# A change to a kernel

A Trainium2 kernel in raw Bass. Each change is traced through the code before it is run; then its result is given, and at the end why.

## The inputs

From the reference program:

~~~python
kernel_name = 'mk_flamingo_gated_d2_seqx_r8_46d15c'
~~~

The reference program's inputs, by name, type and shape:

~~~text
x: float32 [2, 256, 128]
ctx_1024: float32 [2, 512, 128]
mask_1x1xSxS2_bk0: bool [1, 1, 256, 512]
mask_BxSxS2_bk1: bool [2, 256, 512]
g_xattn: float32 [2]
g_ffn: float32 [2]
L0_xattn_Wq: float32 [128, 128]
L0_xattn_bq: float32 [128]
L0_xattn_Wk: float32 [128, 128]
L0_xattn_bk: float32 [128]
L0_xattn_Wv: float32 [128, 128]
L0_xattn_bv: float32 [128]
L0_xattn_Wo: float32 [128, 128]
L0_xattn_bo: float32 [128]
L0_ffn_weight: float32 [128, 128]
L1_xattn_W_Q: float32 [1024, 128]
L1_xattn_b_Q: float32 [1024]
L1_xattn_W_K: float32 [1024, 128]
L1_xattn_b_K: float32 [1024]
L1_xattn_W_V: float32 [1024, 128]
L1_xattn_b_V: float32 [1024]
L1_xattn_W_out: float32 [128, 1024]
L1_xattn_b_out: float32 [128]
L1_ffn_Wg: float32 [128, 32]
L1_ffn_W1: float32 [32, 128, 64]
L1_ffn_W2: float32 [32, 64, 128]
L1_ffn_W3: float32 [32, 128, 64]
L1_ffn_Ws1: float32 [128, 128]
L1_ffn_Ws2: float32 [128, 128]
L1_ffn_Ws3: float32 [128, 128]
~~~

## The kernel

This version passes the check below. Parts that the changes do not touch are left out, as marked.

~~~python
import concourse.bass as bass
from concourse import mybir
from contextlib import ExitStack
F32 = mybir.dt.float32
F32R = mybir.dt.float32r
BF16 = mybir.dt.bfloat16
U8 = mybir.dt.uint8
ALU = mybir.AluOpType
ACT = mybir.ActivationFunctionType
X = mybir.AxisListType.X
P = 128
B, SQ, SK = 2, 256, 512
TOK = B * SQ
NT = TOK // P
NC = B * SK // P
# ... lines 16 to 21 stand in the diff
PAIRS = EXPERTS // 2
HALVES = PAIRS + 1
LEAD = 6
NS, NP, NCOL = 3, 6, 8
NV = 4
class Block:
    def __init__(self, m, layer, b, g, first):
        self.m, self.layer, self.b, self.g, self.first = m, layer, b, g, first
        self.heads, self.width, self.depth = ((4, 32, 8), (2, 64, 64))[layer]
        self.groups = (4, 8)[layer]
        self.units = self.heads * NQ
        self.end = first + self.units
        last = layer == 1 and b == B - 1 and g == self.groups - 1
        self.mix_at = (self.end + 1, self.end + (1 if last else (2, 3)[layer]))
        self.copy_at = self.mix_at[1] + (2 if layer == 1 and not last else 1)
        self.out_at = self.copy_at + 1
def make_blocks():
    blocks, first = [], 0
    for layer in range(2):
        for b in range(B):
            for g in range((4, 8)[layer]):
                blocks.append(Block(len(blocks), layer, b, g, first))
                first = blocks[-1].end
    return blocks
# ... lines 46 to 63 stand in the diff
            plan.setdefault(Y_DONE[0, b] + o, []).append(job)
    after = {}
    for o, name in ((4, "ln"), (6, "logits"), (11, "rank"), (13, "turn_gate")):
        for b in range(B):
            job = (name, 3, b) if name == "ln" else (name, b)
            (after if b else plan).setdefault(Y_DONE[1, b] + o, []).append(job)
    order = before + [j for t in sorted(plan) for j in plan[t]] + [j for o in sorted(after) for j in after[o]]
    number = {j: n for n, j in enumerate(order)}
# ... lines 72 to 78 left out
    for j in order:
        if j[0] in ("k", "q"):
            count += 2 if j[0] == "q" and BLOCKS[j[1]].layer == 1 else 1
            highs[j] = count
    return before, plan, after, number, place, highs
BEFORE, PLAN, AFTER, NUMBER, PLACE, HIGHS = make_plan()
MORE_ON_ACT = (36, 46, 48, 68, 70, 78, 80, 102, 110, 112)
SPREAD_STEP = 8
SPREAD_AT = [BLOCKS[12].first + 1 + 4 * i for i in range(EXPERTS // SPREAD_STEP)]
def on_act(u):
    return u % 2 == 1 or u in MORE_ON_ACT
def unit(u):
    k = [k for k in BLOCKS if k.first <= u < k.end][0]
    return (k, *divmod(u - k.first, NQ))
def build(nc, a, out):
    ctx = ExitStack()
    with ctx:
        def sb(name, shape, dt=F32):
            return ctx.enter_context(nc.sbuf_tensor(name, shape, dt))
        def sem(name):
            return ctx.enter_context(nc.semaphore(name))
        bank = [ctx.enter_context(nc.psum_tensor(f"bank{i}", [P, 512], F32)) for i in range(8)]
        score_bank = bank[0:2]
        turn_bank = bank[2:4]
        mix_bank, y_bank = bank[4], bank[7]
        job_banks = bank[5:7]
# ... lines 105 to 124 stand in the diff
        probs = sb("probs", [P, NP, SK])
        neg_max = sb("neg_max", [P, NCOL])
        sums = sb("sums", [P, NCOL])
        rsum = sb("rsum", [P, NCOL])
        probsT = sb("probsT", [P, 2, 4, NK, SQ])
        mixT = sb("mixT", [P, 2, SQ])
        val = sb("val", [P, NV, NK, P])
# ... lines 132 to 142 stand in the diff
        bo0 = sb("bo0", [P, P])
        m0_u8 = sb("m0_u8", [P, NQ, SK], U8)
# ... lines 145 to 154 stand in the diff
        mask1 = sb("mask1", [P, B, NQ, SK], BF16)
        k1_high = sb("k1_high", [P, 2, SK], F32R)
        k1_both = sb("k1_both", [P, 2, 2, SK], F32R)
        q1_both = sb("q1_both", [P, 2, 2, SQ], F32R)
        q1_high = sb("q1_high", [P, 2, 2, SQ], F32R)
        fw = sb("fw", [P, P])
# ... lines 161 to 164 left out
        xh = sb("xh", [P, NQ, P])
        xq = sb("xq", [P, NQ, P])
        xqT = sb("xqT", [P, SQ])
        qs = sb("qs", [P, 3, NQ])
# ... lines 169 to 174 stand in the diff
        ex = sb("ex", [P, NQ, EXPERTS])
        sc = sb("sc", [P, NQ, EXPERTS])
        top8 = sb("top8", [P, NQ, 8])
        above = sb("above", [P, NQ, EXPERTS])
# ... lines 179 to 182 left out
        sel_b = sb("sel_b", [P, NT, EXPERTS], BF16)
        kept = sb("kept", [P, NQ, EXPERTS])
        wgt = sb("wgt", [P, NQ, 2, EXPERTS])
        ones32 = sb("ones32", [P, EXPERTS])
        ones_b = sb("ones_b", [P, P], BF16)
        before_b = sb("before_b", [P, P], BF16)
        gate_hi = sb("gate_hi", [2 * EXPERTS, SQ], F32R)
# ... lines 190 to 209 stand in the diff
        rstd_ready = sem("rstd_ready")
        minus_ready = sem("minus_ready")
        xn_ready = sem("xn_ready")
# ... lines 213 to 222 left out
        job_done = sem("job_done")
# ... lines 224 to 229 left out
        q0_ready = sem("q0_ready")
# ... lines 231 to 240 left out
        g_ready = sem("g_ready")
        silu_ready = sem("silu_ready")
        prod_ready = sem("prod_ready")
# ... lines 244 to 299 stand in the diff
                             x_sb[:, NQ * b:NQ * b + NQ, :]).then_inc(stored, 16)
# ... lines 301 to 342 stand in the diff
                cols = slice(ts[0], ts[-1] + 1)
                pool.tensor_tensor(rstd[:, cols], veps[:, cols], neg_half[:, cols], ALU.pow).then_inc(rstd_ready, 1)
            def norm(u):
                pool.wait_ge(recipped, u + 1)
                p = probs[:, u % NP, :]
                pool.tensor_scalar(p, p, rsum[:, u % NCOL:u % NCOL + 1], 1.0, ALU.mult, ALU.mult).then_inc(normed, 1)
            def q_stack(m):
                pool.wait_ge(*freed(("q", m)))
                if m >= 2:
                    pool.wait_ge(scored, BLOCKS[m - 2].end)
# ... lines 353 to 368 stand in the diff
                    if t == Y_DONE[0, b] + 15:
                        rstd_of(2, b)
                if t == Y_DONE[1, 0] + 2:
                    rstd_of(3, 0)
                if t >= 12 and t % 2 == 0 and t < 12 + 2 * B * NQ:
                    pool.wait_ge(ld["m1"], 16)
                    b, i = divmod((t - 12) // 2, NQ)
                    pool.tensor_scalar(mask1[:, b, i, :], m1_u8[:, b, i, :], -FAR, 0.0, ALU.mult,
                                       ALU.add).then_inc(mask_ready[1], 1)
                if t == TOTAL // 2 + 8:
                    pool.wait_ge(normed, t + LEAD - 2)
                    publish_late(pool.memset(ones32[:, :], 1.0))
                    publish_late(pool.memset(ones_b[:, :], 1.0))
                    publish_late(pool.affine_select(out=before_b[:, :], in_=ones_b[:, :], compare_op=ALU.is_gt,
                                                    fill=0.0, base=0, pattern=[[1, P]], channel_multiplier=-1))
                    publish_late(pool.memset(gateT[64:P, :].bitcast(F32), 0.0))
# ... lines 385 to 395 stand in the diff
                    act.wait_ge(turned, u - NP + 1)
                if u >= NCOL:
                    act.wait_ge(recipped, u - NCOL + 1)
                c = u % NCOL
                act.activation(probs[:, u % NP, :], masked[:, u % NS, :], ACT.Exp, scale=-1.0,
                               bias=neg_max[:, c:c + 1], accum_out=sums[:, c:c + 1]).then_inc(exped, 1)
            def copy_turned(u):
# ... lines 403 to 406 left out
                act.activation(probsT[:, k.m % 2, h, :, qt * P:qt * P + P],
                               turn_bank[u % 2][:, :].rearrange("p (k q) -> p k q", q=P),
                               ACT.Copy).then_inc(copied[u % 2], 1)
            def mix_copy(k):
# ... lines 411 to 413 left out
                act.activation(mixT[:, k.m % 2, :], mix_bank[:, 0:SQ], ACT.Copy).then_inc(mix_copied, 1)
            def job(j):
                name, n = j[0], NUMBER[j]
                if name in ("v", "ffn", "rank"):
# ... lines 418 to 428 stand in the diff
                    if k.layer == 0:
                        high, sign, bias = ((high_q, lo_q, minus_bq0), (high_k, lo_k, minus_bk0))[name == "k"]
                        if k.m == 0:
                            act.wait_ge(minus_ready, 2)
                        else:
                            act.wait_ge(*freed((name, k.m - 1)))
                        act.activation(high[:, :], job_bank[:, 0:cols], ACT.Identity, bias=bias[:, row],
# ... lines 436 to 442 stand in the diff
                    if name == "k":
                        act.activation(k1_high[:, i, :], job_bank[:, :], ACT.Identity, bias=bias[:, row]).then_inc(high_ready, 1)
                        act.wait_ge(high_ready, HIGHS[j])
                        for h in range(2):
                            act.activation(k1_both[own[1 - h], i, h, :], k1_high[own[h], i, :], ACT.Copy).then_inc(cross_ready, 1)
                    else:
                        for h in range(2):
                            act.activation(q1_high[own[h], i, h, :], job_bank[own[h], 0:cols], ACT.Identity,
                                           bias=bias[own[h], row]).then_inc(high_ready, 1)
                elif name == "ln":
                    ts = ln_tiles(*j[1:])
                    act.activation(xnT[:, j[1] % 3, ts[0] * P:(ts[-1] + 1) * P], job_bank[:, 0:len(ts) * P],
                                   ACT.Copy).then_inc(free, 1)
                elif name == "rotate":
                    act.activation(xh[:, :, :].rearrange("p t c -> p (t c)"), job_bank[:, 0:SQ], ACT.Copy).then_inc(free, 1)
                elif name == "turn_fw":
                    act.activation(fwT[:, :], job_bank[:, 0:P], ACT.Copy).then_inc(free, 1)
                elif name == "turn_xq":
                    act.activation(xqT[:, :], job_bank[:, 0:SQ], ACT.Copy).then_inc(free, 1)
                elif name == "logits":
                    act.wait_ge(lmax_ready, j[1] + 1)
                    for t in range(NQ):
                        ins = act.activation(ex[:, t, :], job_bank[:, t * EXPERTS:(t + 1) * EXPERTS], ACT.Exp,
                                             bias=lg[:, t:t + 1], accum_out=ls[:, t:t + 1])
                        ins.then_inc(*((free, 1) if t == NQ - 1 else (half_done, 1)))
# ... lines 468 to 479 stand in the diff
                    if t == k.copy_at:
                        mix_copy(k)
                for j in PLAN.get(t - 1, ()):
# ... lines 483 to 487 left out
            for t in range(-LEAD, EXPERTS_AT):
                attend(t)
                if t in SPREAD_AT:
                    e = SPREAD_AT.index(t) * SPREAD_STEP
                    for half in range(2):
                        rows, c = slice(EXPERTS * half, EXPERTS * (half + 1)), EXPERTS * half + e
                        act.activation(spread[rows, e:e + SPREAD_STEP, :],
                                       ident[rows, c:c + SPREAD_STEP].unsqueeze(2).to_broadcast([EXPERTS, SPREAD_STEP, HID]),
                                       ACT.Copy).then_inc(spread_ready, 1)
# ... lines 497 to 509 left out
        def _(dve):
            steps = [0]
            def step(ins):
                steps[0] += 1
                ins.then_inc(dve_step, 1)
                dve.wait_ge(dve_step, steps[0])
            def steps_of(instructions):
                for ins in instructions:
                    steps[0] += 1
                    ins.then_inc(dve_step, 1)
                dve.wait_ge(dve_step, steps[0])
            def ln_stats(n, b):
                ts = ln_tiles(n, b)
                steps_of([dve.bn_stats(stats[:, t, :], x_sb[:, t, :]) for t in ts])
                steps_of([dve.bn_aggr(mv[:, t, :], stats[:, t, :]) for t in ts])
                cols = slice(ts[0], ts[-1] + 1)
                dve.tensor_scalar(veps[:, cols], mv[:, cols, 1], LN_EPS, None, ALU.add).then_inc(var_ready, 1)
            def ln_norm(n, b):
                dve.wait_ge(rstd_ready, LN[n, b] + 1)
                for t in ln_tiles(n, b):
                    dve.tensor_scalar(xn[:, t, :], x_sb[:, t, :], mv[:, t, 0:1], rstd[:, t:t + 1],
                                      ALU.subtract, ALU.mult).then_inc(xn_ready, 1)
# ... lines 532 to 563 left out
            def job(j):
                name, n = j[0], NUMBER[j]
                job_bank, free = job_banks[PLACE[j][0]], job_free[PLACE[j][0]]
                if name == "v":
# ... lines 568 to 571 left out
                    if k.layer == 0:
                        dst = val[:, k.m % NV, :, :].rearrange("p k (j c) -> p k j c", c=32)[:, :, :, 0:8]
                        src = job_bank[:, :].rearrange("p (k j c) -> p k j c", j=4, c=32)[:, :, :, 0:8]
                        bias = bv0[:, 32 * k.g:32 * k.g + 32].rearrange("p (j c) -> p j c", c=8).unsqueeze(1)\
# ... lines 576 to 633 left out
            def ternary(part):
                if part == 0:
                    dve.wait_ge(ld["fw"], 16)
                    step(dve.tensor_reduce(fcol[:, 0:1], fw[:, :], X, ALU.add, apply_absolute_value=True))
                    step(dve.tensor_scalar(fcol[:, 1:2], fcol[:, 0:1], 1.0 / P, 1e-5, ALU.mult, ALU.max))
                    step(dve.reciprocal(fcol[:, 2:3], fcol[:, 1:2]))
                elif part == 1:
                    step(dve.tensor_scalar(fq[:, :], fw[:, :], fcol[:, 2:3], None, ALU.mult))
                    steps_of([dve.tensor_scalar(fs[:, 0, :], fq[:, :], 0.5, None, ALU.is_gt),
                              dve.tensor_scalar(fs[:, 1, :], fq[:, :], -0.5, None, ALU.is_lt)])
                elif part == 2:
                    step(dve.tensor_tensor(fs[:, 0, :], fs[:, 0, :], fs[:, 1, :], ALU.subtract))
                    step(dve.scalar_tensor_tensor(out=fs[:, 1, :], in0=fs[:, 0, :], scalar=fcol[:, 1:2], in1=fw[:, :],
                                                  op0=ALU.mult, op1=ALU.subtract))
                    dve.tensor_tensor(fq[:, :], fw[:, :], fs[:, 1, :], ALU.add).then_inc(fw_ready, 1)
            def feed_forward(b, o):
# ... lines 650 to 659 left out
                if o == 14:
                    j = ("ffn", b)
                    n = NUMBER[j]
                    job_bank, free = job_banks[PLACE[j][0]], job_free[PLACE[j][0]]
                    dve.wait_ge(job_done, n + 1)
                    x = x_sb[:, NQ * b:NQ * b + NQ, :]
                    dve.scalar_tensor_tensor(out=x, in0=job_bank[:, 0:SQ].rearrange("p (t c) -> p t c", c=P),
                                             scalar=tanh_g[:, 2:3], in1=x, op0=ALU.mult, op1=ALU.add).then_inc(free, 1)
                    dve.wait_ge(*freed(("ffn", b)))
# ... lines 669 to 672 left out
            def router(b, o):
# ... lines 674 to 680 left out
                if o == 7 - b:
                    dve.wait_ge(job_done, NUMBER["logits", b] + 1)
                    job_bank = job_banks[PLACE["logits", b][0]]
                    logits = job_bank[:, 0:NQ * EXPERTS].rearrange("p (t e) -> p t e", e=EXPERTS)
                    dve.tensor_reduce(lg[:, :], logits, X, ALU.max, negate=True).then_inc(lmax_ready, 1)
                if o == 8:
                    dve.wait_ge(late_ready, 7)
                    dve.wait_ge(*freed(("logits", b)))
# ... lines 689 to 697 left out
                if o == 10:
                    steps_of([dve.tensor_tensor_scan(run[:, t, :], ones32[:, :], equal[:, t, :], 0.0, ALU.mult, ALU.add)
                              for t in range(NQ)])
                    step(dve.tensor_tensor(run[:, :, :], run[:, :, :], room[:, :].unsqueeze(2).to_broadcast([P, NQ, EXPERTS]), ALU.is_le))
                    step(dve.tensor_tensor(run[:, :, :], run[:, :, :], equal[:, :, :], ALU.mult))
                    step(dve.tensor_tensor(sel[:, :, :], run[:, :, :], above[:, :, :], ALU.add))
                    dve.tensor_copy(sel_b[:, NQ * b:NQ * b + NQ, :], sel[:, :, :]).then_inc(sel_ready, 1)
                if o == 12:
                    j = ("rank", b)
                    n = NUMBER[j]
                    job_bank, free = job_banks[PLACE[j][0]], job_free[PLACE[j][0]]
                    dve.wait_ge(job_done, n + 1)
                    rank = job_bank[:, 0:NQ * EXPERTS].rearrange("p (t e) -> p t e", e=EXPERTS)
                    dve.scalar_tensor_tensor(out=kept[:, :, :], in0=rank, scalar=float(CAP), in1=sel[:, :, :],
                                             op0=ALU.is_lt, op1=ALU.mult).then_inc(free, 1)
                    dve.wait_ge(*freed(("rank", b)))
                    for i in range(2):
                        dve.tensor_tensor(wgt[:, :, i, :], kept[:, :, :], sc[:, :, :], ALU.mult).then_inc(wgt_ready, 1)
                if o == 14:
                    dve.wait_ge(*freed(("turn_gate", b)))
# ... lines 718 to 739 stand in the diff
                    dve.wait_ge(mask_ready[1], B * NQ)
                if 0 <= t + LEAD - 1 < TOTAL:
                    mask_max(t + LEAD - 1)
                if 0 <= t + LEAD - 3 < TOTAL:
                    recip(t + LEAD - 3)
                for j in PLAN.get(t - 1, ()):
# ... lines 746 to 751 stand in the diff
            for b in range(B):
                for p in range(HALVES):
                    n = b * HALVES + p
# ... lines 755 to 759 left out
                    if p < PAIRS:
                        dve.tensor_tensor(prod[:, i, :], v_bank[i][:, 0:SQ], silu[:, i, :], ALU.mult).then_inc(prod_ready, 1)
                        dve.wait_ge(g_ready, b * PAIRS + p + 1)
                        dve.wait_ge(prod_ready, b * PAIRS + p + 1)
                        dve.tensor_tensor(hidT[:, i, :], g_bank[:, 0:SQ], prod[:, i, :], ALU.mult).then_inc(hid_ready, 1)
                    else:
                        dve.tensor_tensor(hidT[:, i, :], v_bank[i][:, 0:SQ], silu[:, i, :], ALU.mult).then_inc(hid_ready, 1)
                    if b == 0:
                        router(1, EXPERTS_AT + p - Y_DONE[1, 1])
                dve.wait_ge(down_done, (b + 1) * HALVES)
                add_y(2, b, None, 3)
        @block.tensor
        def _(pe):
            def turn_tiles(dst, tiles, rows=P):
                for t, src in enumerate(tiles):
                    ins = pe.transpose(dst[0:rows, t * P:t * P + P], src, ident[:, :])
                return ins
            def job(j):
                name, (i, before) = j[0], PLACE[j]
# ... lines 779 to 796 stand in the diff
                        ins = pe.matmul(job_bank[:, :], wT[:, 1, :], ctxT[:, k.b * SK:k.b * SK + SK], start=True, stop=True)
                    else:
                        for i in range(NK):
                            c = (k.b * NK + i) * P
                            ins = pe.matmul(job_bank[:, i * P:i * P + P], ctxT[:, c:c + P], wT[:, 2, :], start=True, stop=True)
                elif name == "ln":
                    pe.wait_ge(xn_ready, xn_count(*j[1:]))
                    ins = turn_tiles(job_bank, [xn[:, t, :] for t in ln_tiles(*j[1:])])
                elif name == "rotate":
                    pe.wait_ge(ld["had"], 16)
                    pe.wait_ge(*freed(("ln", 1, j[1])))
                    b = j[1]
                    for t in range(NQ):
                        c = b * SQ + t * P
                        ins = pe.matmul(job_bank[:, t * P:t * P + P], xnT[:, 1, c:c + P], had[:, :], start=True, stop=True)
                elif name == "turn_xq":
                    pe.wait_ge(xq_ready, j[1] + 1)
                    ins = turn_tiles(job_bank, [xq[:, t, :] for t in range(NQ)])
                elif name == "turn_fw":
                    pe.wait_ge(fw_ready, 1)
                    ins = turn_tiles(job_bank, [fq[:, :]])
                elif name == "ffn":
                    pe.wait_ge(*freed(("turn_fw",)))
                    pe.wait_ge(*freed(("turn_xq", j[1])))
# ... lines 821 to 827 stand in the diff
                        ins = pe.matmul(job_bank[:, t * EXPERTS:(t + 1) * EXPERTS], xnT[:, 0, c:c + P], wg[:, :],
                                        start=True, stop=True)
                elif name == "rank":
                    pe.wait_ge(sel_ready, j[1] + 1)
                    for i in range(NQ):
                        t = j[1] * NQ + i
                        for s in range(t + 1):
                            ins = pe.matmul(job_bank[:, i * EXPERTS:(i + 1) * EXPERTS],
                                            (before_b if s == t else ones_b)[:, :], sel_b[:, s, :],
                                            start=(s == 0), stop=(s == t))
                else:
                    pe.wait_ge(wgt_ready, 2 * j[1] + 2)
                    ins = turn_tiles(job_bank, [wgt[:, t, :, :].rearrange("p a e -> p (a e)") for t in range(NQ)],
                                     rows=2 * EXPERTS)
                ins.then_inc(job_done, 1)
            def scores(u):
                k, h, qt = unit(u)
                dst = score_bank[u % 2][:, :]
                i, q = k.m % 2, slice(qt * P, qt * P + P)
                pe.wait_ge(*freed(("k", k.m)))
                if u >= 2:
                    pe.wait_ge(maxed, u - 1)
                if k.layer == 0:
                    pe.wait_ge(q0_ready, 4 * k.m + h + 1)
                    pe.matmul(dst, q0[:, i, h, q], k0[:, i, :], start=True, stop=True).then_inc(scored, 1)
                else:
                    pe.wait_ge(*freed(("q", k.m)))
# ... lines 855 to 857 left out
                    pe.matmul(dst, q1_both[:, i, h, q], k1_both[:, i, h, :], start=False, stop=True).then_inc(scored, 1)
            def turn(u):
# ... lines 860 to 862 left out
                turn_tiles(turn_bank[u % 2], [probs[:, u % NP, i * P:i * P + P] for i in range(NK)]).then_inc(turned, 1)
            def mix(k, half):
                if half == 0:
                    for i in range(2):
                        pe.wait_ge(copied[i], k.end // 2)
                    pe.wait_ge(*freed(("v", k.m)))
# ... lines 869 to 871 left out
                for i in range(half * NK // 2, (half + 1) * NK // 2):
                    for h in range(k.heads):
                        ins = pe.matmul(mix_bank[w * h:w * h + w, 0:SQ], val[:, k.m % NV, i, w * h:w * h + w],
                                        probsT[:, k.m % 2, h, i, :], start=(i == 0), stop=(i == NK - 1))
                if half == 1:
                    ins.then_inc(mixed, 1)
            def project_out(k):
                pe.wait_ge(mix_copied, k.m + 1)
                if k.g == 0 and (k.layer or k.b):
                    pe.wait_ge(y_used, 2 * k.layer + k.b)
                for t in range(NQ):
                    c = k.b * SQ + t * P
                    ins = pe.matmul(y_bank[:, c:c + P], mixT[:, k.m % 2, t * P:t * P + P],
# ... lines 885 to 900 stand in the diff
                for j in PLAN.get(t, ()):
                    job(j)
                for k in BLOCKS:
# ... lines 904 to 912 left out
            def down(n):
                b, p = divmod(n, HALVES)
                pe.wait_ge(hid_ready, n + 1)
                for t in range(NQ):
                    ins = pe.matmul(moe_bank[b][:, t * P:t * P + P], hidT[:, n % 2, t * P:t * P + P], we2[:, p, :],
                                    start=(p == 0 and t == 0), stop=(p == PAIRS), skip_group_check=True)
                ins.then_inc(down_done, 1)
# ... lines 920 to 923 left out
            for b in range(B):
                xT = xnT[:, 0, b * SQ:b * SQ + SQ]
                for p in range(HALVES):
# ... lines 927 to 934 left out
                    pe.matmul(u_bank[i][:, 0:SQ], we1[:, p, :], xT, start=True, stop=True).then_inc(u_ready, 1)
                    if n >= 2:
                        pe.wait_ge(hid_ready, n - 1)
                    pe.matmul(v_bank[i][:, 0:SQ], we3[:, p, :], xT, start=True, stop=True).then_inc(v_ready, 1)
                    if p < PAIRS:
# ... lines 940 to 945 left out
                    if n >= 1:
                        down(n - 1)
                    if b == 0:
# ... lines 949 to 959 stand in the diff
    from concourse import mybir as _mybir
    from concourse.bass_utils import run_bass_kernel_spmd as _run
    nc = _bacc.Bacc("TRN2", target_bir_lowering=False, num_devices=1)
    arrays, args = {}, {}
# ... lines 964 to 975 stand in the diff
    return r.results[0]["out_0"]
~~~

## The check

Each version is built for the chip and then run in the instruction-level simulator with its race detector on. The run must end, and the outputs must be finite and agree with the reference within bounds. A version can fail by a data race, a semaphore race, a deadlock, NaN or inf, wrong values, a read of memory that it has not written, or a refusal by the build. The simulator fills memory that was never written with NaN and refuses most reads of bytes that still belong to an earlier tile. The race detector takes semaphore waits and drains, with what follows from them, as order. Queue order serves between TensorE's matmuls and transposes, except in the row-tile case below; on another engine it does not order a compute instruction's write after an earlier compute instruction's read, whatever the distance. It also counts as data races, when nothing orders them, two engines on one PSUM bank and 32-partition quadrant, reads included; two matmuls from different row tiles of one tiling mode into one bank and quadrant; and two Pool instructions in which different Q7 cores both read or both write the same 16 partitions, the cores being counted from each operand's start partition. A wait on an engine's compute instruction covers its earlier compute instructions. Most reads of SBUF or PSUM bytes last written under another tensor's name are refused, padding included.

## Change 1, to the kernel above

~~~diff
--- before.py
+++ after.py
@@ -16,6 +16,10 @@
 NQ = SQ // P
 NK = SK // P
 LN_EPS = 1e-5
+COL, NCOLS = {}, 0
+for _name, _n in (("bq0", 4), ("bk0", 4), ("bq1", 8), ("bk1", 8), ("gates", 4), ("lo_k", 1), ("lo_q", 1),
+                  ("head_row", 4), ("neg_half", 4)):
+    COL[_name], NCOLS = slice(NCOLS, NCOLS + _n), NCOLS + _n
 FAR = 1.7e38
 EXPERTS, HID, TOP = 32, 64, 4
 CAP = 4 * TOK * TOP // EXPERTS
@@ -46,18 +50,17 @@
 BLOCKS = make_blocks()
 TOTAL = BLOCKS[-1].end
 EXPERTS_AT = TOTAL + 2
+LN01_AT = 6
 Y_DONE = {(k.layer, k.b): k.out_at + 1 for k in BLOCKS if k.g == k.groups - 1}
 def make_plan():
-    before = [("weights", 0), ("k", 0), ("ln", 0, 0), ("q", 0), ("v", 0), ("weights", 1)]
+    before = [("k", 0), ("ln", 0, 0), ("q", 0), ("v", 0)]
     plan = {}
-    ahead = ({"weights": 17, "k": 13, "q": 11, "v": 10}, {"k": 11, "q": 9, "v": 4})
+    ahead = ({"k": 13, "q": 11, "v": 10}, {"k": 11, "q": 9, "v": 4})
     for k in BLOCKS[1:]:
-        if k.layer == 1 and k.b == 0:
-            plan.setdefault(BLOCKS[k.g].first, []).append(("weights", k.m))
         for name, slots in ahead[k.layer].items():
-            if name != "weights" or (k.b == 0 and k.m > 1):
-                plan.setdefault(k.first - slots, []).append((name, k.m))
+            plan.setdefault(k.first - slots, []).append((name, k.m))
     plan.setdefault(4, []).append(("turn_fw",))
+    plan.setdefault(LN01_AT + 5, []).append(("ln", 0, 1))
     for b in range(B):
         for o, job in ((4, ("ln", 1, b)), (7, ("rotate", b)), (11, ("turn_xq", b)), (13, ("ffn", b)),
                        (17, ("ln", 2, b))):
@@ -105,20 +108,19 @@
         u_bank, v_bank, g_bank, moe_bank = bank[0:2], bank[2:4], bank[5], (bank[4], bank[7])
         ident = sb("ident", [P, P])
         had = sb("had", [P, P])
-        lo_k = sb("lo_k", [P, 1])
-        lo_q = sb("lo_q", [P, 1])
-        head_row = sb("head_row", [P, 4])
-        gates = sb("gates", [P, 4])
+        cols = sb("cols", [P, NCOLS])
+        lo_k, lo_q = cols[:, COL["lo_k"]], cols[:, COL["lo_q"]]
+        head_row, gates = cols[:, COL["head_row"]], cols[:, COL["gates"]]
+        bq0, bk0, bq1, bk1 = (cols[:, COL[n]] for n in ("bq0", "bk0", "bq1", "bk1"))
+        neg_half = cols[:, COL["neg_half"]]
         tanh_g = sb("tanh_g", [P, 4])
         x_sb = sb("x_sb", [P, NT, P])
-        ctx_sb = sb("ctx_sb", [P, NC, P])
         ctxT = sb("ctxT", [P, NC * P])
         xn = sb("xn", [P, NT, P])
         xnT = sb("xnT", [P, 3, TOK])
         stats = sb("stats", [P, NT, 6])
         mv = sb("mv", [P, NT, 2])
         veps = sb("veps", [P, NT])
-        neg_half = sb("neg_half", [P, NT])
         rstd = sb("rstd", [P, NT])
         tmp = sb("tmp", [P, NQ, P])
         masked = sb("masked", [P, NS, SK])
@@ -132,11 +134,7 @@
         high_k = sb("high_k", [P, SK], F32R)
         high_q = sb("high_q", [P, SQ], F32R)
         stack_f = sb("stack_f", [P, SQ])
-        w0 = sb("w0", [P, 4, 4, P])
         w0T = sb("w0T", [P, 4, 4, P])
-        wo0 = sb("wo0", [P, P])
-        bq0 = sb("bq0", [P, 4])
-        bk0 = sb("bk0", [P, 4])
         minus_bq0 = sb("minus_bq0", [P, 4])
         minus_bk0 = sb("minus_bk0", [P, 4])
         bv0 = sb("bv0", [P, P])
@@ -145,10 +143,7 @@
         mask0 = sb("mask0", [P, NQ, SK], BF16)
         k0 = sb("k0", [P, 2, SK], F32R)
         q0 = sb("q0", [P, 2, 4, SQ], F32R)
-        w1 = sb("w1", [P, 8, 4, P])
         w1T = sb("w1T", [P, 8, 4, P])
-        bq1 = sb("bq1", [P, 8])
-        bk1 = sb("bk1", [P, 8])
         bv1 = sb("bv1", [P, 8 * P])
         bo1 = sb("bo1", [P, P])
         m1_u8 = sb("m1_u8", [P, B, NQ, SK], U8)
@@ -169,6 +164,7 @@
         wg = sb("wg", [P, EXPERTS])
         we1 = sb("we1", [P, HALVES, P])
         we3 = sb("we3", [P, HALVES, P])
+        we2 = sb("we2", [P, HALVES, P])
         lg = sb("lg", [P, NQ])
         ls = sb("ls", [P, NQ])
         lr = sb("lr", [P, NQ])
@@ -190,20 +186,13 @@
         gate_full = sb("gate_full", [2 * EXPERTS, SQ])
         spread = q0[:, :, :, :].rearrange("p i h t -> p (i h t)").rearrange("p (e h) -> p e h", h=HID)
         gateT = k0[:, 0, :]
-        we2 = w1[:, :, :, :].rearrange("p g a c -> p (g a) c")[:, 0:HALVES, :]
         flat = probsT[:, :, :, :, :].rearrange("p a h k q -> p (a h k q)")
         silu, prod, hidT = (flat[:, 2 * SQ * i:2 * SQ * (i + 1)].rearrange("p (i t) -> p i t", i=2) for i in range(3))
         ld = {n: sem("ld_" + n) for n in (
-            "x", "ctx0", "ctx1", "g", "had", "w0", "wo0", "b0", "bv0", "m0", "w1", "b1", "bv1", "m1", "fw", "moe")}
-        zeros_ready = sem("zeros_ready")
-        const_ready = sem("const_ready")
-        pool_step = sem("pool_step")
-        wo0_ready = sem("wo0_ready")
+            "x0", "x1", "ctx0", "ctx1", "cols", "ident", "had", "w00", "w0", "bv0", "m0", "w1", "bv1", "m1", "fw", "moe")}
         late_ready = sem("late_ready")
         mask_ready = [sem("mask0_ready"), sem("mask1_ready")]
         tanh_ready = sem("tanh_ready")
-        ctx_turned = sem("ctx_turned")
-        ctxT_ready = sem("ctxT_ready")
         fw_ready = sem("fw_ready")
         dve_step = sem("dve_step")
         var_ready = sem("var_ready")
@@ -244,56 +233,33 @@
         hid_ready = sem("hid_ready")
         down_done = sem("down_done")
         stored = sem("stored")
-        LN = {(0, 0): 0, (1, 0): 1, (2, 0): 2, (1, 1): 3, (2, 1): 4, (3, 0): 5, (3, 1): 6}
+        LN = {(0, 0): 0, (0, 1): 1, (1, 0): 2, (2, 0): 3, (1, 1): 4, (2, 1): 5, (3, 0): 6, (3, 1): 7}
         def ln_tiles(n, b):
-            return range(NT) if n == 0 else range(NQ * b, NQ * b + NQ)
+            return range(NQ * b, NQ * b + NQ)
         def xn_count(n, b):
-            return NT + NQ * LN[n, b]
+            return NQ * (LN[n, b] + 1)
         def freed(job):
             return job_free[PLACE[job][0]], PLACE[job][1] + 1
         block = ctx.enter_context(nc.Block())
         @block.sync
         def _(sp):
-            ctx_t = a["ctx_1024"].rearrange("b (t p) d -> p (b t) d", p=P)
-            for r in range(4):
-                sp.dma_start(w0[32 * r:32 * r + 32, :, 1, :],
-                             a["L0_xattn_Wk"].rearrange("(g p) d -> p g d", p=32)).then_inc(ld["w0"], 16)
-            sp.dma_start(ctx_sb[:, 0:4, :], ctx_t[:, 0:4, :]).then_inc(ld["ctx0"], 16)
-            sp.dma_start(x_sb[:, :, :], a["x"].rearrange("b (t p) d -> p (b t) d", p=P)).then_inc(ld["x"], 16)
-            sp.dma_start(ctx_sb[:, 4:8, :], ctx_t[:, 4:8, :]).then_inc(ld["ctx1"], 16)
-            for r in range(4):
-                rows = slice(32 * r, 32 * r + 32)
-                sp.dma_start(w0[rows, :, 0, :], a["L0_xattn_Wq"].rearrange("(g p) d -> p g d", p=32)).then_inc(ld["w0"], 16)
+            sp.dma_start(x_sb[:, 0:NQ, :], a["x"][:, 0:NQ, :]).then_inc(ld["x0"], 16)
+            sp.dma_start(ctxT[:, 0:SK], a["ctxT"][:, 0:SK]).then_inc(ld["ctx0"], 16)
+            sp.dma_start(m0_u8[:, :, :], a["mask0"]).then_inc(ld["m0"], 16)
+            sp.dma_start(bv0[:, :], a["L0_xattn_bv"].partition_broadcast(P)).then_inc(ld["bv0"], 16)
+            sp.dma_start(bo0[:, :], a["L0_xattn_bo"].partition_broadcast(P)).then_inc(ld["bv0"], 16)
+            sp.dma_start(w0T[:, 1:4, :, :], a["w0T"][:, 1:4, :, :]).then_inc(ld["w0"], 16)
             sp.dma_start(fw[:, :], a["L0_ffn_weight"]).then_inc(ld["fw"], 16)
-            for r in range(4):
-                rows = slice(32 * r, 32 * r + 32)
-                for t, w in ((bk0, "L0_xattn_bk"), (bq0, "L0_xattn_bq")):
-                    sp.dma_start(t[rows, :], a[w].rearrange("(g p) -> p g", p=32),
-                                 allow_slow_non_contiguous=True).then_inc(ld["b0"], 16)
-            sp.dma_start(bv0[:, :], a["L0_xattn_bv"].partition_broadcast(P)).then_inc(ld["bv0"], 16)
-            sp.dma_start(m0_u8[:, :, :], a["mask_1x1xSxS2_bk0"].rearrange("a c (t p) k -> p (a c t) k", p=P)).then_inc(ld["m0"], 16)
-            sp.dma_start(gates[:, 0:2], a["g_xattn"].partition_broadcast(P)).then_inc(ld["g"], 16)
-            sp.dma_start(gates[:, 2:4], a["g_ffn"].partition_broadcast(P)).then_inc(ld["g"], 16)
-            sp.dma_start(bo0[:, :], a["L0_xattn_bo"].partition_broadcast(P)).then_inc(ld["bv0"], 16)
+            sp.dma_start(x_sb[:, NQ:NT, :], a["x"][:, NQ:NT, :]).then_inc(ld["x1"], 16)
+            sp.dma_start(ctxT[:, SK:2 * SK], a["ctxT"][:, SK:2 * SK]).then_inc(ld["ctx1"], 16)
             sp.dma_start(had[:, :], a["hadamard"]).then_inc(ld["had"], 16)
-            for t, w in ((bk1, "L1_xattn_b_K"), (bq1, "L1_xattn_b_Q")):
-                sp.dma_start(t[:, :], a[w].rearrange("(g p) -> p g", p=P),
-                             allow_slow_non_contiguous=True).then_inc(ld["b1"], 16)
+            sp.dma_start(m1_u8[:, :, :, :], a["mask1"]).then_inc(ld["m1"], 16)
+            sp.dma_start(w1T[:, :, :, :], a["w1T"]).then_inc(ld["w1"], 16)
             sp.dma_start(bv1[:, :], a["L1_xattn_b_V"].partition_broadcast(P)).then_inc(ld["bv1"], 16)
             sp.dma_start(bo1[:, :], a["L1_xattn_b_out"].partition_broadcast(P)).then_inc(ld["bv1"], 16)
-            for i, name in enumerate(("L1_xattn_W_Q", "L1_xattn_W_K", "L1_xattn_W_V")):
-                sp.dma_start(w1[:, :, i, :], a[name].rearrange("(g p) d -> p g d", p=P)).then_inc(ld["w1"], 16)
-            sp.dma_start(w1[:, :, 3, :], a["L1_xattn_W_out"].rearrange("o (g c) -> o g c", c=P)).then_inc(ld["w1"], 16)
-            sp.dma_start(m1_u8[:, :, :, :].rearrange("p b t k -> p (b t) k"),
-                         a["mask_BxSxS2_bk1"].rearrange("b (t p) k -> p (b t) k", p=P)).then_inc(ld["m1"], 16)
             sp.dma_start(wg[:, :], a["L1_ffn_Wg"]).then_inc(ld["moe"], 16)
-            for s, w, shared in ((we1, "L1_ffn_W1", "L1_ffn_Ws1"), (we3, "L1_ffn_W3", "L1_ffn_Ws3")):
-                sp.dma_start(s[:, 0:PAIRS, :].rearrange("p q (e h) -> p (q e) h", h=HID),
-                             a[w].rearrange("e d h -> d e h")).then_inc(ld["moe"], 16)
-                sp.dma_start(s[:, PAIRS, :], a[shared]).then_inc(ld["moe"], 16)
-            sp.wait_ge(job_done, NUMBER["weights", 15] + 1)
-            sp.dma_start(we2[:, 0:PAIRS, :], a["L1_ffn_W2"].rearrange("(q e) h d -> (e h) q d", e=2)).then_inc(ld["moe"], 16)
-            sp.dma_start(we2[:, PAIRS, :], a["L1_ffn_Ws2"]).then_inc(ld["moe"], 16)
+            for w, name in ((we1, "we1"), (we3, "we3"), (we2, "we2")):
+                sp.dma_start(w[:, :, :], a[name]).then_inc(ld["moe"], 16)
             for b in range(B):
                 sp.wait_ge(y_used, 5 + b)
                 sp.dma_start(out.rearrange("b (t p) d -> p b t d", p=P)[:, b, :, :],
@@ -301,42 +267,11 @@
             sp.wait_ge(stored, 16 * B)
         @block.gpsimd
         def _(pool):
-            steps, told, late = [0], [0], [0]
-            def step(ins):
-                steps[0] += 1
-                ins.then_inc(pool_step, 1)
-                pool.wait_ge(pool_step, steps[0])
-            def publish(ins):
-                told[0] += 1
-                ins.then_inc(const_ready, 1)
-                pool.wait_ge(const_ready, told[0])
+            late = [0]
             def publish_late(ins):
                 late[0] += 1
                 ins.then_inc(late_ready, 1)
                 pool.wait_ge(late_ready, late[0])
-            pool.memset(w0[:, :, 2:4, :], 0.0).then_inc(zeros_ready, 1)
-            step(pool.memset(ident[:, :], 0.0))
-            publish(pool.affine_select(out=ident[:, :], in_=ident[:, :], compare_op=ALU.not_equal, fill=1.0,
-                                       base=0, pattern=[[-1, P]], channel_multiplier=1))
-            publish(pool.memset(neg_half[:, :], -0.5))
-            for q, (sign_k, sign_q) in enumerate(((0.0, 0.0), (-1.0, 0.0), (0.0, -1.0), (-1.0, -1.0))):
-                rows = slice(32 * q, 32 * q + 32)
-                publish(pool.memset(lo_k[rows, :], sign_k))
-                publish(pool.memset(lo_q[rows, :], sign_q))
-            step(pool.memset(head_row[:, :], 1.0))
-            for r in range(4):
-                rows = head_row[32 * r:32 * r + 32, :]
-                step(pool.affine_select(out=rows, in_=rows, compare_op=ALU.is_ge, fill=0.0, base=0,
-                                        pattern=[[-8, 4]], channel_multiplier=1))
-                step(pool.affine_select(out=rows, in_=rows, compare_op=ALU.is_ge, fill=0.0, base=7,
-                                        pattern=[[8, 4]], channel_multiplier=-1))
-            pool.wait_ge(zeros_ready, 1)
-            pool.wait_ge(ld["wo0"], 16)
-            pool.tensor_copy(w0[:, :, 3, :].rearrange("p g (j c) -> p g j c", c=32)[:, :, :, 0:8],
-                             wo0[:, :].rearrange("p (g j c) -> p g j c", j=4, c=8)).then_inc(wo0_ready, 1)
-            publish_late(pool.memset(val[:, :, :, :], 0.0))
-            publish_late(pool.memset(q1_high[64:P, :, 0, :].bitcast(F32), 0.0))
-            publish_late(pool.memset(q1_high[0:64, :, 1, :].bitcast(F32), 0.0))
             def rstd_of(n, b):
                 pool.wait_ge(var_ready, LN[n, b] + 1)
                 ts = ln_tiles(n, b)
@@ -353,16 +288,22 @@
                 for j in range(4):
                     pool.tensor_scalar(q0[:, m % 2, j, :], stack_f[:, :], head_row[:, j:j + 1], 1.0,
                                        ALU.mult, ALU.mult).then_inc(q0_ready, 1)
+            publish_late(pool.memset(val[:, :, :, :], 0.0))
+            pool.wait_ge(ld["cols"], 16)
             rstd_of(0, 0)
             pool.wait_ge(ld["m0"], 16)
             pool.tensor_scalar(mask0[:, :, :], m0_u8[:, :, :], FAR, -FAR, ALU.mult, ALU.add).then_inc(mask_ready[0], 1)
             q_stack(0)
+            publish_late(pool.memset(q1_high[64:P, :, 0, :].bitcast(F32), 0.0))
+            publish_late(pool.memset(q1_high[0:64, :, 1, :].bitcast(F32), 0.0))
             for t in range(-LEAD, TOTAL):
                 if 0 <= t + LEAD - 3 < TOTAL:
                     norm(t + LEAD - 3)
                 for job in PLAN.get(t - 1, ()):
                     if job[0] == "q" and BLOCKS[job[1]].layer == 0:
                         q_stack(job[1])
+                if t == LN01_AT + 1:
+                    rstd_of(0, 1)
                 for b in range(B):
                     if t == Y_DONE[0, b] + 2:
                         rstd_of(1, b)
@@ -385,11 +326,9 @@
             rstd_of(3, 1)
         @block.scalar
         def _(act):
-            act.dma_start(wo0[:, :], a["L0_xattn_Wo"]).then_inc(ld["wo0"], 16)
-            act.wait_ge(zeros_ready, 1)
-            for j in range(4):
-                act.dma_start(w0[32 * j:32 * j + 8, :, 2, :],
-                              a["L0_xattn_Wv"].rearrange("(g j p) d -> j p g d", j=4, p=8)[j]).then_inc(ld["w0"], 16)
+            act.dma_start(w0T[:, 0, :, :], a["w0T"][:, 0, :, :]).then_inc(ld["w00"], 16)
+            act.dma_start(cols[:, :], a["cols"]).then_inc(ld["cols"], 16)
+            act.dma_start(ident[:, :], a["ident"]).then_inc(ld["ident"], 16)
             def exp(u):
                 act.wait_ge(maxed, u + 1)
                 if u >= NP:
@@ -418,11 +357,7 @@
                     return
                 job_bank, free = job_banks[PLACE[j][0]], job_free[PLACE[j][0]]
                 act.wait_ge(job_done, n + 1)
-                if name == "weights":
-                    k = BLOCKS[j[1]]
-                    act.activation((w0T, w1T)[k.layer][:, k.g, :, :].rearrange("p a c -> p (a c)"), job_bank[:, :],
-                                   ACT.Copy).then_inc(free, 1)
-                elif name in ("k", "q"):
+                if name in ("k", "q"):
                     k = BLOCKS[j[1]]
                     cols = SK if name == "k" else SQ
                     i, row = k.m % 2, slice(k.g, k.g + 1)
@@ -436,7 +371,6 @@
                                        scale=sign[:, 0:1]).then_inc(high_ready, 1)
                         return
                     bias = (bq1, bk1)[name == "k"]
-                    act.wait_ge(ld["b1"], 32)
                     act.wait_ge(scored, BLOCKS[k.m - 2].end)
                     act.wait_ge(late_ready, 3)
                     own = [slice(64 * h, 64 * h + 64) for h in range(2)]
@@ -468,12 +402,9 @@
                 elif name == "turn_gate":
                     act.activation(gate_full[:, :], job_bank[0:2 * EXPERTS, 0:SQ], ACT.Copy).then_inc(gate_copied, 1)
                     act.activation(gate_hi[:, :], job_bank[0:2 * EXPERTS, 0:SQ], ACT.Copy).then_inc(free, 1)
-            for i in range(2):
-                act.wait_ge(ctx_turned, i + 1)
-                act.activation(ctxT[:, 512 * i:512 * i + 512], turn_bank[i][:, :], ACT.Copy).then_inc(ctxT_ready, 1)
+            act.wait_ge(ld["cols"], 16)
             for j in BEFORE:
                 job(j)
-            act.wait_ge(ld["g"], 32)
             act.activation(tanh_g[:, :], gates[:, :], ACT.Tanh).then_inc(tanh_ready, 1)
             def attend(t):
                 for k in BLOCKS:
@@ -718,22 +649,17 @@
                     dve.scalar_tensor_tensor(out=gateT[0:2 * EXPERTS, b * SQ:b * SQ + SQ], in0=gate_hi[:, :].bitcast(F32),
                                              scalar=lo_k[0:2 * EXPERTS, 0:1], in1=gate_full[:, :],
                                              op0=ALU.mult, op1=ALU.add).then_inc(gateT_ready, 1)
-            dve.wait_ge(ld["x"], 16)
+            dve.wait_ge(ld["cols"], 16)
+            for dst, bias, sign in ((minus_bk0, bk0, lo_k), (minus_bq0, bq0, lo_q)):
+                dve.tensor_scalar(dst[:, :], bias[:, :], sign[:, 0:1], None, ALU.mult).then_inc(minus_ready, 1)
+            dve.wait_ge(ld["x0"], 16)
             ln_stats(0, 0)
             ln_norm(0, 0)
-            dve.wait_ge(const_ready, 10)
-            dve.wait_ge(ld["b0"], 16 * 8)
-            for dst, bias, sign in ((minus_bk0, bk0, lo_k), (minus_bq0, bq0, lo_q)):
-                dve.tensor_scalar(dst[:, :], bias[:, :], sign[:, 0:1], None, ALU.mult).then_inc(minus_ready, 1)
-            ternary(0)
-            ternary(1)
             dve.wait_ge(late_ready, 1)
             for n, j in enumerate(BEFORE):
                 if j[0] == "v":
                     dve.wait_ge(ld["bv0"], 32)
                 job(j)
-                if n == 1:
-                    ternary(2)
             dve.wait_ge(mask_ready[0], 1)
             for t in range(-LEAD, EXPERTS_AT):
                 if t + LEAD - 1 == TOTAL // 2:
@@ -746,6 +672,13 @@
                     job(j)
                 if 0 <= t - 1 < TOTAL and not on_act(t - 1):
                     copy_turned(t - 1)
+                if t in (-4, -3, -2):
+                    ternary(t + 4)
+                if t == LN01_AT:
+                    dve.wait_ge(ld["x1"], 16)
+                    ln_stats(0, 1)
+                if t == LN01_AT + 2:
+                    ln_norm(0, 1)
                 for b in range(B):
                     feed_forward(b, t - Y_DONE[0, b])
                 router(0, t - Y_DONE[1, 0])
@@ -779,18 +712,15 @@
                 job_bank = job_banks[i]
                 if before:
                     pe.wait_ge(job_free[i], before)
-                if name in ("weights", "k", "q", "v"):
+                if name in ("k", "q", "v"):
                     k = BLOCKS[j[1]]
                     wT = (w0T, w1T)[k.layer][:, k.g, :, :]
-                    if name != "weights":
-                        pe.wait_ge(*freed(("weights", k.m - k.b * k.groups)))
-                    if name == "weights":
-                        if k.layer == 1 and k.g == 0:
-                            pe.wait_ge(ld["w1"], 64)
-                        w = (w0, w1)[k.layer]
-                        ins = turn_tiles(job_bank, [w[:, k.g, i, :] for i in range(4)])
-                    elif name == "q":
-                        pe.wait_ge(*freed(("ln", 2 * k.layer, k.b * k.layer)))
+                    if k.b == 0:
+                        pe.wait_ge(ld["w1" if k.layer else "w0" if k.g else "w00"], 16)
+                    if name != "q":
+                        pe.wait_ge(ld[f"ctx{k.b}"], 16)
+                    if name == "q":
+                        pe.wait_ge(*freed(("ln", 2 * k.layer, k.b)))
                         ins = pe.matmul(job_bank[:, 0:SQ], wT[:, 0, :], xnT[:, 2 * k.layer, k.b * SQ:k.b * SQ + SQ],
                                         start=True, stop=True)
                     elif name == "k":
@@ -821,7 +751,7 @@
                     for t in range(NQ):
                         ins = pe.matmul(job_bank[:, t * P:t * P + P], xqT[:, t * P:t * P + P], fwT[:, :], start=True, stop=True)
                 elif name == "logits":
-                    pe.wait_ge(ld["moe"], 16 * 7)
+                    pe.wait_ge(ld["moe"], 16 * 4)
                     pe.wait_ge(*freed(("ln", 3, j[1])))
                     for t in range(NQ):
                         c = j[1] * SQ + t * P
@@ -885,16 +815,10 @@
                                     (w0T, w1T)[k.layer][:, k.g, 3, :], start=(k.g == 0 and t == 0),
                                     stop=(k.g == k.groups - 1), skip_group_check=True)
                 ins.then_inc(projected_out, 1)
-            pe.wait_ge(const_ready, 1)
-            for i in range(2):
-                pe.wait_ge(ld[f"ctx{i}"], 16)
-                turn_tiles(turn_bank[i], [ctx_sb[:, 4 * i + t, :] for t in range(4)]).then_inc(ctx_turned, 1)
-            pe.wait_ge(ld["w0"], 16 * 12)
-            pe.wait_ge(wo0_ready, 1)
-            for n, j in enumerate(BEFORE):
+            for j in BEFORE:
+                if j[0] == "ln":
+                    pe.wait_ge(ld["ident"], 16)
                 job(j)
-                if n == 0:
-                    pe.wait_ge(ctxT_ready, 2)
             def attend(t):
                 if 0 <= t + LEAD < TOTAL:
                     scores(t + LEAD)
@@ -949,11 +873,50 @@
                         for j in AFTER.get(EXPERTS_AT + p, ()):
                             job(j)
             down(B * HALVES - 1)
-_INS = ["x", "ctx_1024", "mask_1x1xSxS2_bk0", "mask_BxSxS2_bk1", "g_xattn", "g_ffn", "L0_xattn_Wq", "L0_xattn_bq",
-        "L0_xattn_Wk", "L0_xattn_bk", "L0_xattn_Wv", "L0_xattn_bv", "L0_xattn_Wo", "L0_xattn_bo", "L0_ffn_weight",
-        "L1_xattn_W_Q", "L1_xattn_b_Q", "L1_xattn_W_K", "L1_xattn_b_K", "L1_xattn_W_V", "L1_xattn_b_V",
-        "L1_xattn_W_out", "L1_xattn_b_out", "L1_ffn_Wg", "L1_ffn_W1", "L1_ffn_W2", "L1_ffn_W3", "L1_ffn_Ws1",
-        "L1_ffn_Ws2", "L1_ffn_Ws3"]
+def lay_out(inputs, np):
+    f = {n: np.asarray(v) for n, v in inputs.items()}
+    new = {}
+    new["x"] = f["x"].reshape(NT, P, P).transpose(1, 0, 2)
+    new["ctxT"] = f["ctx_1024"].reshape(B * SK, P).T
+    new["mask0"] = f["mask_1x1xSxS2_bk0"].reshape(NQ, P, SK).transpose(1, 0, 2)
+    new["mask1"] = f["mask_BxSxS2_bk1"].reshape(B, NQ, P, SK).transpose(2, 0, 1, 3)
+    w0T = np.zeros((P, 4, 4, P), np.float32)
+    for i, n in enumerate(("L0_xattn_Wq", "L0_xattn_Wk")):
+        w = f[n].reshape(4, 32, P).transpose(2, 0, 1)
+        w0T[:, :, i, :] = np.tile(w, (1, 1, 4))
+    w0T[:, :, 2, :].reshape(P, 4, 4, 32)[:, :, :, 0:8] = f["L0_xattn_Wv"].reshape(4, 4, 8, P).transpose(3, 0, 1, 2)
+    w0T[:, :, 3, :].reshape(4, 32, 4, P)[:, 0:8] = f["L0_xattn_Wo"].reshape(P, 4, 4, 8).transpose(2, 3, 1, 0)
+    new["w0T"] = w0T
+    w1T = np.empty((P, 8, 4, P), np.float32)
+    for i, n in enumerate(("L1_xattn_W_Q", "L1_xattn_W_K", "L1_xattn_W_V")):
+        w1T[:, :, i, :] = f[n].reshape(8, P, P).transpose(2, 0, 1)
+    w1T[:, :, 3, :] = f["L1_xattn_W_out"].reshape(P, 8, P).transpose(2, 1, 0)
+    new["w1T"] = w1T
+    for n, w, shared in (("we1", "L1_ffn_W1", "L1_ffn_Ws1"), ("we3", "L1_ffn_W3", "L1_ffn_Ws3")):
+        pairs = f[w].reshape(PAIRS, 2, P, HID).transpose(2, 0, 1, 3).reshape(P, PAIRS, P)
+        new[n] = np.concatenate([pairs, f[shared][:, None, :]], 1)
+    pairs = f["L1_ffn_W2"].reshape(PAIRS, P, P).transpose(1, 0, 2)
+    new["we2"] = np.concatenate([pairs, f["L1_ffn_Ws2"][:, None, :]], 1)
+    cols = np.zeros((P, NCOLS), np.float32)
+    for n, w in (("bq0", "L0_xattn_bq"), ("bk0", "L0_xattn_bk")):
+        cols[:, COL[n]] = np.tile(f[w].reshape(4, 32).T, (4, 1))
+    for n, w in (("bq1", "L1_xattn_b_Q"), ("bk1", "L1_xattn_b_K")):
+        cols[:, COL[n]] = f[w].reshape(8, P).T
+    cols[:, COL["gates"]] = np.concatenate([f["g_xattn"], f["g_ffn"]])
+    row = np.arange(P)
+    cols[:, COL["lo_k"]] = np.where(row // 32 % 2, -1.0, 0.0)[:, None]
+    cols[:, COL["lo_q"]] = np.where(row // 64, -1.0, 0.0)[:, None]
+    cols[:, COL["head_row"]] = (row[:, None] % 32 // 8 == np.arange(4))
+    cols[:, COL["neg_half"]] = -0.5
+    new["cols"] = cols
+    new["ident"] = np.eye(P, dtype=np.float32)
+    had = np.array([[1.0]])
+    while had.shape[0] < P:
+        had = np.block([[had, had], [had, -had]])
+    new["hadamard"] = (had / np.sqrt(P)).astype(np.float32)
+    for n in ("L0_xattn_bv", "L0_xattn_bo", "L0_ffn_weight", "L1_xattn_b_V", "L1_xattn_b_out", "L1_ffn_Wg"):
+        new[n] = f[n]
+    return new
 def kernel(**inputs):
     import numpy as _np
     import concourse.bacc as _bacc
@@ -964,12 +927,8 @@
     def give(name, array):
         arrays[f"in_{name}"] = array
         args[name] = nc.dram_tensor(f"in_{name}", array.shape, _mybir.dt.from_np(array.dtype), kind="ExternalInput").ap()
-    for name in _INS:
-        give(name, _np.ascontiguousarray(inputs[name]))
-    had = _np.array([[1.0]])
-    while had.shape[0] < 128:
-        had = _np.block([[had, had], [had, -had]])
-    give("hadamard", (had / _np.sqrt(128)).astype(_np.float32))
+    for name, array in lay_out(inputs, _np).items():
+        give(name, _np.ascontiguousarray(array))
     out = nc.dram_tensor("out_0", (2, 256, 128), _mybir.dt.float32, kind="ExternalOutput").ap()
     build(nc, args, out)
     r = _run(nc, [arrays], core_ids=[0])
~~~

### Trace

1. Hunks in order.
- `COL`, `NCOLS` = 4+4+8+8+4+1+1+4+4 = 38.
- Plan: "weights" jobs removed; `("ln",0,1)` added at slot 11; `LN01_AT = 6`.
- `cols` [128,38] replaces `lo_k`, `lo_q`, `head_row`, `gates`, the q/k biases and `neg_half`; `ctx_sb`, `w0`, `wo0`, `w1` removed; `we2` becomes its own tensor.
- Semaphores: `x0`, `x1`, `cols`, `ident`, `w00` added; six constant/ctx semaphores removed.
- `LN`, `ln_tiles`, `xn_count` split layer-0 LN by batch.
- SP loads rewritten.
- Pool: constants removed, `late_ready` memsets moved, `rstd_of(0,1)` at t=7.
- ACT: three DMAs, waits replaced.
- DVE: prologue reordered, `ternary` at t=-4..-2, `ln_stats(0,1)` at t=6, `ln_norm(0,1)` at t=8.
- PE: new load waits, `moe` count 64, prologue.
- Host `lay_out`.

2. Name `cols`. ACT's `job` assigns `cols = SK if ...` and `rstd_of` assigns `cols = slice(...)`; both are locals of nested functions. `act.dma_start(cols[:, :], a["cols"])` sits in the outer ACT function, which does not assign the name, so it sees the tensor. `gates[:, :]`, `sign[:, 0:1]` and `bias[own[h], row]` are slices of an access pattern, fp32 [P,1] pointers as before. `neg_half` is 4 wide = NT, and `neg_half[:, cols]` uses 0:2 or 2:4.

3. Who waits for `ld["cols"]`? Pool waits before `rstd_of(0, 0)`, covering `neg_half` and `head_row`. ACT waits before `for j in BEFORE`, covering the signs, `bq1`/`bk1` (old `ld["b1"]` wait) and `gates` (old `ld["g"]` wait). DVE waits first of all. The semaphore has one DMA and waits of 16.

4. DMA counts. `bv0`: 2 DMAs, wait 32. `moe`: `wg`, `we1`, `we3`, `we2` = 64 = `16 * 4`, waited in "logits", which on PE precedes the expert loop. `w00`, `w0`, `w1`, `ctx0`, `ctx1`, `x0`, `x1`, `ident`, `m0`, `m1` have one DMA each and waits of 16. No wait can be met by a partial set.

5. PE weights and context. Block 0: `ld["w00"]` covers `w0T[:, 0]`. Blocks 1–3 wait `w0`; block 8 waits `w1`. Batch-1 blocks come later on the same queue, behind those waits. `project_out(k)` reads `[:, k.g, 3, :]` after that block's own jobs. k and v jobs wait `ctx{k.b}`; q does not read `ctxT`.

6. `ident`. PE: `("k",0)` is a matmul; the wait precedes `("ln",0,0)`, the first transpose. ACT reads `ident` at `SPREAD_AT` without its own load wait, but its `act.wait_ge(job_done, n + 1)` for `("ln",0,0)` follows from PE's wait on `ld["ident"]`. Ordered.

7. LN counters. Layer-0 blocks have 8 units: firsts 0, 8, …, 56. Block 3 ends at 32, mix_at (33,34), copy 35, out 36, so Y_DONE[0,0]=37; block 7 gives Y_DONE[0,1]=69. Order of LN passes: (0,0) prologue, (0,1) t=6, (1,0) near 38, (2,0) near 52, (1,1) near 70, (2,1) near 84, then (3,0), (3,1). This matches `LN` 0..7. `var_ready` and `rstd_ready` waits are `LN+1`. `xn_count`: (0,0)=2, (0,1)=4, (1,0)=6, (3,1)=16, each `ln_norm` adding 2. Old (3,1) = 4+12 = 16 agrees.

8. Batch-1 LN chain. DVE t=6: waits `x1`, stats on tiles 2,3, `var_ready`=2. Pool t=7: waits 2, writes `rstd[:, 2:4]`. DVE t=8: waits `rstd_ready` 2, writes `xn[:, 2:4]`, reading `mv` after `steps_of` waited. PE t=11: waits `xn_ready` 4. ACT t=12 copies to `xnT[:, 0, 256:512]`. The first reader is `("q",4)` at 32−11=21, which now waits `freed(("ln", 0, 1))`. For layer 1 the key `("ln",2,b)` is unchanged. Cycle? Pool before t=7 needs `recipped` for u≤10, issued by DVE at t≤7, before DVE's t=8 wait. `q_stack(2)` sits at Pool t=6 (job at slot 5), waiting on `scored` 8 and `freed(("q",2))`, which DVE reaches at t=6 in its PLAN loop, ahead of `ln_stats`. No cycle.

9. Later writers of those bytes. `xnT[:, 0, …]` is rewritten by `("ln",3,b)` long after the q jobs, through `job_done`. `x_sb` tiles 2,3 are updated by DVE near t=69, after PE's `xn_ready` wait covered the reads and later PE increments reached DVE.

10. `late_ready`. Order: `val` 1, `q1_high` 2 and 3, then four more to 7, agreeing with waits 1, 3 and 7. `val` memset is first on Pool and needs nothing. The `q1_high` memsets now follow `q_stack(0)`, which waits `freed(("q",0))`; ACT waits for 3 only in layer-1 jobs at t≥54, so no cycle. New neighbours: `q_stack(0)`'s last `tensor_scalar` (partitions 0–127, writing `q0`) is followed without a wait by the memset of `q1_high[64:P, :, 0, :]`. Counted from the start partition, that memset has core 0 on partitions 64–79, where the `tensor_scalar` has core 4. The check counts "two Pool instructions in which different Q7 cores both read or both write the same 16 partitions". It names partitions, not bytes. Is there an order between them?

11. Before the memset, Pool's last waits are `freed(("q",0))` at the head of `q_stack(0)`. The four `tensor_scalar`s increment `q0_ready`, and Pool never waits on it. `publish_late` waits only after its own instruction. So the memset on 64:128 is unordered against the four full-height writes to `q0`, and possibly against the `mask0` write. The Trainium skill, GPSIMD Engine Reference, warns that consecutive Pool instructions are no barrier between Q7 cores.

12. Did the old order have such a wait? The old sequence was `tensor_copy` to `w0` (incrementing `wo0_ready`), `publish_late(val)` with its wait, then the 64:P memset. The wait on the `val` memset covers all earlier Pool instructions, so the offset memset was fenced. The same habit shows at t=72: `pool.wait_ge(normed, t + LEAD - 2)` and published instructions precede the `gateT[64:P]` memset. The move in this change drops that fence: writes by core 4 (`q0`, partitions 64–79) and by core 0 (`q1_high`, partitions 64–79) have no semaphore between them. The second memset (0:64) follows the first's wait and is ordered.

13. Plan and banks. `PLACE` lines are left out; bank parity shifts with the removed jobs, and all jobs go through `PLACE`/`freed`. `ternary(2)` at DVE t=−2 precedes `("turn_fw",)` at slot 4, and part 0 waits `ld["fw"]`.

14. Host layouts. `w0T[:, :, 2, :].reshape(P,4,4,32)` splits only the last axis, and `w0T[:, :, 3, :].reshape(4,32,4,P)` only the first, so both stay views and the assignments land. Wv row (g,j,p) goes to column 32j+p; Wo column (g,j,c) goes to partition 32j+c; both equal the old transposes. `lo_k` is −1 on quadrants 1,3 and `lo_q` on 2,3, as the old memsets. `head_row` is 1 for 8j ≤ p%32 ≤ 8j+7. `we1` element [d,q,(e h)] and `we2` [(e h),q,d] match the old rearranges. Space shrinks: `w1`, `w0`, `ctx_sb` leave, `we2` (8.5 KiB) enters.

15. Weighing. Counters, load waits and layouts close. The one open item is step 11–12: the offset memset of `q1_high[64:P]` directly behind unfenced full-height Pool writes, which exists on every schedule and arrives early, before the main loop. By the check's Q7 rule this is expected to be reported as a data race; if that rule needed overlapping bytes, the version would pass.

Verdict before the run: it fails with a data race (chance of passing: 22 in 100).

### Result

The version failed with a data race.

~~~text
RaceCondition: Serialization hazard (Pool instruction with Q7 core 4 writing SBUF partitions 64-79 then Pool instruction with Q7 core 0 writing SBUF partitions 64-79): the earlier instruction is Pool instruction #12 and engine Pool is only synchronized with Pool instructions through #7 when the current instruction issues; two Q7 cores both reading, or both writing, the same 16 SBUF partitions at the same time can corrupt data and hang the Pool engine (seen on trn2 hardware). Make the Pool engine wait for the earlier instruction's completion before it issues the current one.
Earlier instruction:
I-88 :  PL TensorScalarPtr out=[dt.float32r@q0_set+768:[[2048, 128], [1, 256]]] in=[dt.float32@stack_f_set:[[256, 128], [1, 256]], dt.float32@cols_set+33:[[38, 128], [1, 1]], 1] op0=AluOpType.mult reverse0=False op1=AluOpType.mult reverse1=False apply_transpose=False is_tensor_scalar_addr=False is_scalar_tensor_tensor=False is_tensor_tensor_scan=False negate_second_output=False  update:S[q0_ready]++1
Current instruction:
I-89 :  PL Memset out=[dt.float32@q1_high_set+65536:[[1024, 64], [512, 2], [1, 256]]] mode=Const constant=0  update:S[late_ready]++1
~~~

## Trying a fix

Step 11 found it. Pool instruction #12 is the last `q0` write of `q_stack(0)`, with core 4 on partitions 64-79; `q1_high[64:P]` has core 0 there, while Pool is synchronized only through #7. A wait on that write's `q0_ready` increment keeps the moved order.

~~~diff
--- before.py
+++ after.py
@@ -295,4 +295,5 @@
             pool.tensor_scalar(mask0[:, :, :], m0_u8[:, :, :], FAR, -FAR, ALU.mult, ALU.add).then_inc(mask_ready[0], 1)
             q_stack(0)
+            pool.wait_ge(q0_ready, 4)
             publish_late(pool.memset(q1_high[64:P, :, 0, :].bitcast(F32), 0.0))
             publish_late(pool.memset(q1_high[0:64, :, 1, :].bitcast(F32), 0.0))
~~~

`q_stack(0)` makes four increments of `q0_ready`, so a wait for 4 covers instruction #12 and every earlier Pool instruction. It needs nothing from another engine, so it adds no cycle, and later increments follow the wait in Pool order. `publish_late` already fences each memset, and the printed `gateT[64:P]` memset has such a fence. The remaining risk is a second fault hidden behind this early stop, in bank placement or the split layer norm. Chance of passing: 87 in 100.

The patched version passed the check.

The run confirms the wait on `q0_ready`; the patched version was not run on a chip. The patch cures the fault: the first `q1_high` memset issues after the `q0` writes. It gives up their overlap on Pool and keeps the change whole. "`publish_late` already fences each memset" is false: its wait comes after its own instruction, so it did not fence the `q1_high[64:P]` memset from the earlier `q0` writes.

## Why change 1 failed

The deciding rule comes from the check and the message: two Pool instructions in which different Q7 cores both read or both write the same 16 partitions need a wait or an explicit drain between them, even on different tensors. In the original kernel `publish_late(pool.memset(val[:, :, :, :], 0.0))` stood directly before these memsets, and its wait on `late_ready` protected them. The Trainium skill, GPSIMD Engine Reference, confirms that consecutive Pool instructions are no barrier between cores.

The trace in hindsight. Steps 10 to 12 decided it. The result settles step 15's doubt: no overlapping bytes are needed. Step 2 is wrong in one detail that decides nothing: `gates[:, :]` is the four-column input of the `ACT.Tanh` activation, not a [P,1] pointer.

Step 10's "t≥54" holds: block 8 starts at 64, its k job is planned at slot 64−11 = 53, and ACT takes its jobs from `PLAN.get(t - 1, ())`, so it meets that job at t = 54.

Step 13 rested on left-out `PLACE` lines. Step 8's placing of `freed(("q",2))` on DVE and step 9's ordering of the `x_sb` update rested on left-out lines too. The patched version keeps all of these unchanged and passed, so the simulator found no fault in them. The trace named no second fault, and the run showed none.

To carry over. When a Pool compute instruction is moved, count the Q7 cores from each operand's start partition, in it and in the Pool instructions before and after it. Where different cores would both read or both write the same 16 partitions, whatever the tensors, check that a wait, direct or through another engine, or an explicit drain orders the later instruction after the earlier one's completion. A helper that waits after its own instruction fences only what follows it.
